# A change to a kernel

A Trainium2 kernel in raw Bass. Each change is traced through the code before it is run; then its result is given, and at the end why.

## The inputs

From the reference program:

~~~python
kernel_name = 'mk_seq_preln_d1_jaxref_r8_92be91'
_drawn_inputs = setup_inputs
def setup_inputs(seed: int=0):
    np.random.seed(seed)
    _w = jnp.asarray
    def _L0_attn_setup():
        import jax, jax.numpy as jnp
        import numpy as np
        B, L, D = (2, 256, 256)
        H, HK = (32, 8)
        HD = D // H
        W = 128
        key = jax.random.key(seed)
        ks = jax.random.split(key, 5)
        s = 1.0 / np.sqrt(D).astype(np.float32)
        return {'x': jax.random.normal(ks[0], (B, L, D), jnp.float32), 'wq': jax.random.normal(ks[1], (D, D), jnp.float32) * s, 'wk': jax.random.normal(ks[2], (D, HK * HD), jnp.float32) * s, 'wv': jax.random.normal(ks[3], (D, HK * HD), jnp.float32) * s, 'wo': jax.random.normal(ks[4], (D, D), jnp.float32) * s}
    _L0_attn_in = _L0_attn_setup()
    def _L0_ffn_setup():
        import jax, jax.numpy as jnp
        import numpy as np
        E, TOPK, H, I, NSH = (8, 2, 256, 640, 2)
        B, S = (2, 128)
        key = jax.random.key(seed)
        ks = jax.random.split(key, 8)
        sc = 0.02
        return {'x': jax.random.normal(ks[0], (B, S, H), dtype=jnp.float32), 'w_router': jax.random.normal(ks[1], (E, H), dtype=jnp.float32), 'wg': jax.random.normal(ks[2], (E, I, H), dtype=jnp.float32) * sc, 'wu': jax.random.normal(ks[3], (E, I, H), dtype=jnp.float32) * sc, 'wd': jax.random.normal(ks[4], (E, H, I), dtype=jnp.float32) * sc, 'sg': jax.random.normal(ks[5], (NSH, I, H), dtype=jnp.float32) * sc, 'su': jax.random.normal(ks[6], (NSH, I, H), dtype=jnp.float32) * sc, 'sd': jax.random.normal(ks[7], (NSH, H, I), dtype=jnp.float32) * sc}
    _L0_ffn_in = _L0_ffn_setup()
    _d = {'L0_attn_x': _L0_attn_in['x'], 'L0_attn_wq': _L0_attn_in['wq'], 'L0_attn_wk': _L0_attn_in['wk'], 'L0_attn_wv': _L0_attn_in['wv'], 'L0_attn_wo': _L0_attn_in['wo'], 'L0_ffn_w_router': _L0_ffn_in['w_router'], 'L0_ffn_wg': _L0_ffn_in['wg'], 'L0_ffn_wu': _L0_ffn_in['wu'], 'L0_ffn_wd': _L0_ffn_in['wd'], 'L0_ffn_sg': _L0_ffn_in['sg'], 'L0_ffn_su': _L0_ffn_in['su'], 'L0_ffn_sd': _L0_ffn_in['sd']}
    _x0 = _d['L0_attn_x']
    _d['L0_attn_x'] = jax.random.normal(jax.random.fold_in(jax.random.key(seed), 1), (2, 1024, 256), dtype=_x0.dtype)
    del _x0
    return _d
def setup_inputs(seed=0):
    import zlib
    import numpy as np
    out = dict(_drawn_inputs(seed))
    spreads = {}
    factors = {'L0_ffn_w_router': 3.41, 'L0_ffn_wg': 2.991, 'L0_ffn_wu': 2.963, 'L0_ffn_wd': 2.961}
    for name, (base, spread) in spreads.items():
        noise = np.random.default_rng([zlib.crc32(name.encode()), seed]).standard_normal(out[name].shape)
        drawn = base * np.exp(spread * noise) if base else spread * noise
        out[name] = jnp.asarray(drawn.astype(out[name].dtype))
    for name, factor in factors.items():
        out[name] = (out[name] * factor).astype(out[name].dtype)
    return out
~~~

## The kernel

This version passes the check below. Parts that the changes do not touch are left out, as marked.

~~~python
from contextlib import ExitStack
import numpy as np
import concourse.bass as bass
from concourse import mybir
P = 128
B, L, D = 2, 1024, 256
T = B * L
NT = T // P
H, KV, HD = 32, 8, 8
REP = H // KV
BAND = 128
E, TOPK, I, NSH = 8, 2, 640, 2
KD = D // P
KI = I // P
NC = 4
# ... lines 16 to 24 left out
TWO_ONES = 1.0 + 0x3F80 / 2.0 ** 23
# ... lines 26 to 31 left out
HALF = P // 2
# ... lines 33 to 49 left out
QC, KT = L // 512, L // P
# ... lines 51 to 57 left out
PLAIN, MIXED, MERGED = "plain", "mixed", "merged"
# ... lines 59 to 63 left out
UNIT = [(a, kt) for a in range(QP) for kt in range(KT)]
# ... lines 65 to 77 left out
EXPS = exponentials()
# ... lines 79 to 99 left out
ISSUE = issue_order()
# ... lines 101 to 108 left out
def slot_of_unit(k):
    a, kt = UNIT[k]
    if kt in plain_of(a):
        return 6 + plain_of(a).index(kt)
    return 3 * (a % 2) + (kt - 2 * a + 1)
SLOT = [slot_of_unit(k) for k in range(UNITS)]
def exps_of(k):
    a, kt = UNIT[k]
    if kt in plain_of(a):
        return EXPS.index((PLAIN, a, kt))
    return max(MERGED_AT[a], MIXED_AT[a])
def slots_written(e):
    kind, a, kt = EXPS[e]
# ... lines 122 to 143 left out
def masks_before(k):
    a, kt = UNIT[k]
    m = 3 + 4 * (a - 1)
    if kt in plain_of(a):
# ... lines 148 to 154 left out
TURN = {1: -1, 2: 6, 3: 13}
def turned(step, after):
# ... lines 157 to 162 stand in the diff
    shift_scr = nc.dram_tensor("shift_scr", [NG, SHIFT_ROWS, REP * KT, P], BF16).ap()
    w_scr = nc.dram_tensor("w_scr", [E * BLOCKS, P, 2, BW], F32).ap()
# ... lines 165 to 167 left out
    with ctx:
        def sb(name, shape, dt=F32):
            return ctx.enter_context(nc.sbuf_tensor(name, shape, dt))[tuple(slice(None) for _ in shape)]
        def sem(name):
            return ctx.enter_context(nc.semaphore(name))
# ... lines 173 to 205 left out
        before = sb("before", [P, P], BF16)
        onesb = sb("onesb", [P, P], BF16)
        exp_of_one = sb("exp_of_one", [P, 1])
        keep = sb("keep", [P, 2, P])
# ... lines 210 to 276 left out
        qst = carve(2 * REP // 2 * L // 2).bitcast(BF16).rearrange("p (s h q) -> p s h q", s=2, h=REP // 2)
        kst = carve(2 * L // 2).bitcast(BF16).rearrange("p (s k) -> p s k", s=2)
# ... lines 279 to 288 left out
        assert top[0] <= ARENA - QC * 512
# ... lines 290 to 296 left out
        gact = carve(2 * I).rearrange("p (s i) -> p s i", s=2)
# ... lines 298 to 304 stand in the diff
        qk_stored = [sem("qk_stored0"), sem("qk_stored1")]
        shift_stored, shift_in = sem("shift_stored"), sem("shift_in")
        m_in, m_scores, m_free, m_t, m_shift = (sem(n) for n in ("m_in", "m_scores", "m_free", "m_t", "m_shift"))
        m_step = sem("m_step")
        st_in = [sem("st_in0"), sem("st_in1")]
        s_ready, s_free, masked, p_free, acc_free = (sem(n) for n in ("s_ready", "s_free", "masked", "p_free", "acc_free"))
        x_ready = sem("x_ready")
        v_staged, merged, keep_ready = sem("v_staged"), sem("merged"), sem("keep_ready")
        o_stored = [sem("o_stored0"), sem("o_stored1")]
        c_in, c_oT, c_proj, c_xn, c_kept, c_tp = (sem(n) for n in ("c_in", "c_oT", "c_proj", "c_xn", "c_kept", "c_tp"))
        c_xT, c_xTc, c_lg, c_lsb = (sem(n) for n in ("c_xT", "c_xTc", "c_lg", "c_lsb"))
        r_exp, r_sel, r_rank, r_hot, r_table, r_tiles, r_index = (sem(n) for n in (
            "r_exp", "r_sel", "r_rank", "r_hot", "r_table", "r_tiles", "r_index"))
        w_raw, w_stored = [sem("w_raw0"), sem("w_raw1")], [sem("w_stored0"), sem("w_stored1")]
        w_hi, w_split, w_ready = sem("w_hi"), sem("w_split"), sem("w_ready")
        w_loaded = [sem(f"w_loaded{n}") for n in range(WSLOTS)]
        c_xlo, s_hi, s_split, e_xlo, e_hThi, r_pos, r_pos_hot, r_place = (sem(n) for n in (
            "c_xlo", "s_hi", "s_split", "e_xlo", "e_hThi", "r_pos", "r_pos_hot", "r_place"))
        s_gu, s_act, s_hid, s_down, s_out = (sem(n) for n in ("s_gu", "s_act", "s_hid", "s_down", "s_out"))
        e_in = [sem("e_in0"), sem("e_in1")]
        e_tx, e_xT, e_gu, e_act, e_hid, e_th, e_hT, e_mm, e_y = (sem(n) for n in (
            "e_tx", "e_xT", "e_gu", "e_act", "e_hid", "e_th", "e_hT", "e_mm", "e_y"))
        row_out = [sem(f"row_out{c}") for c in range(NC)]
        e_added = [sem("e_added0"), sem("e_added1")]
        y_free, now_ix = sem("y_free"), sem("now_ix")
        c_added = sem("c_added")
        shift_low, shift_high = sem("shift_low"), sem("shift_high")
        apart = sem("apart")
        ln_var, ln_sd = sem("ln_var"), sem("ln_sd")
        first_const, zero_ready, ident_ready, vaug_ready, qst_zero, qst_ones, ones_ready = (sem(n) for n in (
            "first_const", "zero_ready", "ident_ready", "vaug_ready", "qst_zero", "qst_ones", "ones_ready"))
        x_in = [sem(f"x_in{c}") for c in range(NC)]
        a_sq, a_norm, u_norm, u_top, u_root, u_row, u_flag = (sem(n) for n in (
            "a_sq", "a_norm", "u_norm", "u_top", "u_root", "u_row", "u_flag"))
        u_shift, u_step, a_normax = sem("u_shift"), sem("u_step"), sem("a_normax")
        band_ready = sem("band_ready")
        N_FIRST = 3
        N_CONST = 11
        A_LN = 2 * TPC + 1 + TPC - 1
        A_DVE = A_LN
        C_DVE = 4 + TPC + 2 * TPC + 1 + TPC - 1
        QK_STORE = 16 * 3
# ... lines 347 to 349 left out
        def wait_apart(eng, what, value):
            eng.wait_ge(what, value)
            eng.sem_inc(apart, 1)
        def layernorm(eng, src, dst, base, n0, xn_done, round_, sums=True):
# ... lines 354 to 358 left out
            for t in range(TPC):
                wait_apart(eng, dve_step, base + n0 + t + 1)
                nc.vector.bn_aggr(meanvar[:, t, :], stats[:, t, :]).then_inc(dve_step, 1)
                n += 1
            eng.wait_ge(dve_step, base + n)
            nc.vector.tensor_scalar(rstd[:, :], meanvar[:, :, 1], EPS, None, ALU.add).then_inc(ln_var, 1)
            eng.wait_ge(ln_sd, round_)
            nc.vector.reciprocal(rstd[:, :], rstd[:, :]).then_inc(dve_step, 1)
            n += 1
            eng.wait_ge(dve_step, base + n)
            for t in range(TPC):
                last = nc.vector.tensor_scalar(dst(t), src(t), meanvar[:, t, 0:1], rstd[:, t:t + 1],
# ... lines 371 to 373 left out
                    n += 1
# ... lines 375 to 384 stand in the diff
            return pairs
        q_rows = q_scr.rearrange("a n d (h l) -> a (n d h) l", l=L)
        def store_parts(eng, c):
            b, qc = divmod(c, QC)
            for m in range(3):
                eng.wait_ge(a_p2, c * 3 + m + 1)
                r0, r = (b * (H * HD) + m * P, P) if m < 2 else (b * (KV * HD), KV * HD)
                rows = (q_rows if m < 2 else k_scr)[:, r0:r0 + r, qc * CT:(qc + 1) * CT]
                eng.dma_start(rows.rearrange("a r t -> r a t"), parts[0:r, qc, m, :, :]).then_inc(qk_stored[qc], 16)
        @block.sync
        def _(sp):
            def load_rows(eng, t0, t1, c):
                eng.dma_start(xres[:, t0:t1, :], x[t0 * P:t1 * P, :].rearrange("(t p) d -> p t d", p=P)) \
# ... lines 398 to 407 left out
            sp.wait_ge(zero_ready, 1)
# ... lines 409 to 412 left out
            def load_all_products(n):
                for r in range(PARTS):
                    sp.dma_start(gqst[r * 24:(r + 1) * 24, :, :],
                                 q_scr[:, ds(n, 1)].rearrange("a o d x -> (o d) a x")).then_inc(m_in, 16)
                    sp.dma_start(gkst[r * 24:(r + 1) * 24, :],
                                 k_scr[r, ds(n * HD, HD), :].unsqueeze(1).to_broadcast([HD, PARTS, L])) \
                        .then_inc(m_in, 16)
            def load_stack(n, s):
                for half in range(2):
                    x0, r0 = half * (REP // 2 * L), half * HALF + FIRST_PART
                    for r, m in enumerate(PARTNERS):
                        sp.dma_start(qst[r0:r0 + m * HD, s, :, :],
                                     q_scr[0:m, ds(n, 1), :, x0:x0 + REP // 2 * L].rearrange("a o d x -> (o d) a x")) \
                            .then_inc(st_in[s], 16)
                        sp.dma_start(kst[r0:r0 + m * HD, s, :],
                                     k_scr[r, ds(n * HD, HD), :].unsqueeze(1).to_broadcast([HD, m, L])) \
# ... lines 429 to 431 left out
                store_parts(sp, c)
# ... lines 433 to 438 stand in the diff
            load_stack(1, 1)
            sp.wait_ge(shift_stored, 32 + FIRST)
            def load_shift(n, s, landed):
                for half in range(2):
                    r0, n0 = half * HALF + 1, half * (REP // 2 * KT)
                    sp.dma_start(qst[r0:r0 + SHIFT_ROWS, s, :, :],
                                 shift_scr[ds(n, 1), :, n0:n0 + REP // 2 * KT, :]
                                 .rearrange("o a (h t) q -> (o a) h (t q)", h=REP // 2)).then_inc(landed, 16)
            sp.wait_ge(u_flag, 1)
            with sp.If(sp.value_load(flag[0:1, 0:1], min_val=0, max_val=1) > 0):
                for qc in range(QC):
                    sp.wait_ge(qk_stored[qc], B * QK_STORE + FIRST)
                with sp.Fori(0, NG) as n:
                    sp.wait_ge(m_scores, n * (REP * KT) + FIRST)
# ... lines 453 to 457 left out
                sp.wait_ge(m_scores, NG * REP * KT + FIRST)
# ... lines 459 to 537 left out
            def store_rows(c):
                sp.wait_ge(s_out, c * TPC + TPC + FIRST)
                sp.dma_start(out[c * CT:(c + 1) * CT, :].rearrange("(t p) d -> p t d", p=P),
                             xres[:, c * TPC:(c + 1) * TPC, :]).then_inc(row_out[c], 16)
            for c in range(NC - 1):
                store_rows(c)
            sp.wait_ge(c_lsb, NC + FIRST)
            sp.wait_ge(c_kept, 16 * NC + FIRST)
            sp.wait_ge(r_table, TOPK)
# ... lines 547 to 554 stand in the diff
                tiles = sp.value_load(tile_end[0:1, e - WSLOTS:e - WSLOTS + 1], min_val=0, max_val=NTILE)
                sp.wait_ge(e_mm, tiles + FIRST)
                load_expert(e)
            pairs = sp.value_load(last_pairs[0:1, 0:1], min_val=LEAST_PAIRS - 2, max_val=NTILE // 2 - 2)
# ... lines 559 to 561 left out
        def _(pool):
            n = [0]
            def step(ins):
                n[0] += 1
                ins.then_inc(pool_step, 1)
                pool.wait_ge(pool_step, n[0])
            step(nc.gpsimd.memset(ident[:, :], 0.0))
            nc.gpsimd.affine_select(out=ident[:, :], in_=ident[:, :], compare_op=ALU.not_equal, fill=1.0, base=0,
                                    pattern=[[-1, P]], channel_multiplier=1).then_inc(ident_ready, 1)
            nc.gpsimd.memset(zero[:, :], 0.0).then_inc(zero_ready, 1)
            pool.wait_ge(zero_ready, 1)
# ... lines 573 to 575 left out
            for w, rows in enumerate((REP * HD, HD)):
                step(nc.gpsimd.affine_select(out=headsum[:, w, :], in_=headsum[:, w, :], compare_op=ALU.is_ge, fill=0.0,
                                             base=0, pattern=[[-rows, 32]], channel_multiplier=1))
                nc.gpsimd.affine_select(out=headsum[:, w, :], in_=headsum[:, w, :], compare_op=ALU.is_ge, fill=0.0,
                                        base=rows - 1, pattern=[[rows, 32]], channel_multiplier=-1) \
                    .then_inc(first_const, 1)
            nc.gpsimd.memset(ones_row[:, :], 1.0).then_inc(ones_ready, 1)
            step(nc.gpsimd.memset(before[:, :], 1.0))
            nc.gpsimd.affine_select(out=before[:, :], in_=before[:, :], compare_op=ALU.is_gt, fill=0.0, base=0,
                                    pattern=[[1, P]], channel_multiplier=-1).then_inc(const, 1)
            nc.gpsimd.memset(onesb[:, :], 1.0).then_inc(const, 1)
            nc.gpsimd.iota(steps[:, :], [[1, NTILE]], base=0, channel_multiplier=0,
                           allow_small_or_imprecise_dtypes=True).then_inc(const, 1)
            nc.gpsimd.memset(tile_first[:, :], 1.0).then_inc(const, 1)
            nc.gpsimd.iota(adds_before[:, :].rearrange("p (i a) -> p i a", a=2), [[16, NTILE // 2], [16, 2]], base=0,
                           channel_multiplier=0, allow_small_or_imprecise_dtypes=True).then_inc(const, 1)
            nc.gpsimd.iota(row_no[:, :], [[0, NTILE]], base=0, channel_multiplier=1,
                           allow_small_or_imprecise_dtypes=True).then_inc(const, 1)
            nc.gpsimd.iota(column[:, :], [[1, P]], base=0, channel_multiplier=0,
                           allow_small_or_imprecise_dtypes=True).then_inc(const, 1)
            nc.gpsimd.iota(token_less_T[:, :], [[P, NT]], base=-T, channel_multiplier=1,
                           allow_small_or_imprecise_dtypes=True).then_inc(const, 1)
            nc.gpsimd.iota(tile_starts[:, :], [[P, NTILE + 1]], base=0, channel_multiplier=0,
                           allow_small_or_imprecise_dtypes=True).then_inc(const, 1)
            for p in range(2):
                pool.wait_ge(e_added[p], 16)
            nc.gpsimd.iota(prio[:, :, :], [[0, NT], [-1, E]], base=E, channel_multiplier=0,
                           allow_small_or_imprecise_dtypes=True).then_inc(const, 1)
            pool.wait_ge(a_xn, 2)
# ... lines 605 to 617 stand in the diff
                                         base=(KT - 1) * P, pattern=[[-1, wide]], channel_multiplier=1))
# ... lines 619 to 629 stand in the diff
                    pattern=[[0, REP], [-1 if own else 1, P]], channel_multiplier=1 if own else -1).then_inc(masked, 1)
            def exp_done(n, e):
                wait_apart(pool, s_free, n * NEXP + (BUFS + e + 1))
            def mask_pair(n, a):
                left, right = slice(0, P), slice(P, QW)
                both, own = prob[:, SLOT[source_of(a)]], prob[:, SLOT[own_of(a)]]
# ... lines 636 to 651 left out
            def stage(dst, src, n):
                nc.gpsimd.tensor_copy(dst, src).then_inc(now_ix, 1)
# ... lines 654 to 693 left out
        def _(act):
# ... lines 695 to 698 left out
            def xT1_out(c):
                act.wait_ge(a_tp, c + 1)
                for k in range(KD if c else 1):
                    nc.scalar.copy(x1T[:, c % 2, k, :], ps[:, k, :]).then_inc(a_xT, 1)
            def first_parts(c, between):
# ... lines 704 to 706 left out
                def first(m):
                    act.wait_ge(a_proj, c * 3 + m + 1)
                    nc.scalar.copy(parts[0:rows(m), qc, m, 0, :], ps[0:rows(m), 2 + m, :]).then_inc(a_p0, 1)
# ... lines 710 to 714 left out
                def second(m):
                    act.wait_ge(a_rem, c * 3 + m + 1)
                    nc.scalar.copy(parts[0:rows(m), qc, m, 1, :], rem[0:rows(m), qc, m, :]).then_inc(a_p1, 1)
# ... lines 718 to 726 left out
            def values_out(c):
                b, qc = divmod(c, QC)
                act.wait_ge(vaug_ready, 1)
                act.wait_ge(a_v, c + 1)
                nc.scalar.copy(vaug[:, b * KV:(b + 1) * KV, qc * TPC:(qc + 1) * TPC, 0:HD],
                               ps[:, 5, 0:TPC * KV * HD].rearrange("p (t g d) -> p g t d", t=TPC, g=KV)).then_inc(a_vsb, 1)
# ... lines 733 to 739 stand in the diff
            for c in range(NC):
                first_parts(c, (lambda: xT1_out(c + 1)) if c + 1 < NC else (lambda: None))
# ... lines 742 to 746 left out
            act.wait_ge(const, N_CONST)
# ... lines 748 to 755 stand in the diff
                apart_by = (SLOT[k1] * REP * 2 + side1) * P - first
# ... lines 757 to 760 left out
            for n in range(NG):
                for e, (kind, a, kt) in enumerate(EXPS):
# ... lines 763 to 765 left out
                    if kind == MERGED:
# ... lines 767 to 770 left out
                    if kind == PLAIN:
# ... lines 772 to 784 left out
            def x2_out(c):
                act.wait_ge(c_tp, c + 1)
                for k in range(KD):
                    nc.scalar.copy(x2T[:, 0, k, ds(c * CT, CT)], ps[:, XT_BANK[c] + k, :]).then_inc(c_xT, 1)
                act.dma_start(xn_scr[ds(c * CT, CT), :].rearrange("(t p) d -> p t d", p=P), xnc if c else xnc_first) \
                    .then_inc(c_kept, 16)
            def shared(c):
                for q in range(STEPS):
# ... lines 793 to 797 left out
                    nc.scalar.copy(hsh[:, q % HR, 0, :], hsf[:, q % 2, :]).then_inc(s_hi, 1)
# ... lines 799 to 809 left out
            def xT_out(j, p):
                act.wait_ge(e_tx, j + 1)
                nc.scalar.copy(xsT[:, p, 0], ps[:, 7, 0:D].rearrange("p (k t) -> p k t", k=KD)).then_inc(e_xT, 1)
            def hT_out(j, p):
                act.wait_ge(e_th, j + 1)
                nc.scalar.copy(hidT[:, p, 0].rearrange("p k t -> p (k t)"),
                               ps[:, 4:6, :].rearrange("p b n -> p (b n)")[:, 0:I]).then_inc(e_hThi, 1)
            def gate(j, p):
                act.wait_ge(e_gu, j + 1)
# ... lines 819 to 826 stand in the diff
                    hT_out(j, p)
                    gate(j + 1, 1 - p)
                    xT_out(j + 2, p)
            act.wait_ge(r_tiles, 5)
            j = for_pairs(act, 1, pair) * 2 + 2
# ... lines 832 to 835 left out
        def _(dve):
            dve.sem_inc(m_free, 2)
            dve.sem_inc(a_p1, 3)
# ... lines 839 to 844 stand in the diff
                if 0 in tiles:
                    dve.wait_ge(x_in[c], 16 if c else 32)
# ... lines 847 to 854 left out
            def rows_out(c):
# ... lines 856 to 858 left out
                for t in range(TPC):
                    nc.vector.tensor_scalar(xn1[:, c % 2, t, :], rows_of(c, t), meanvar[:, t, 0:1], rstd[:, t:t + 1],
                                            ALU.subtract, ALU.mult).then_inc(a_xn if t == TPC - 1 else dve_step, 1)
            def last_parts(c, ahead):
# ... lines 863 to 873 left out
                def third(m):
                    r = rows(m)
                    dve.wait_ge(a_p1, c * 3 + (m + 1 + 3))
                    nc.vector.tensor_tensor(parts[0:r, qc, m, 2, :], rem[0:r, qc, m, :], parts[0:r, qc, m, 1, :],
                                            ALU.subtract).then_inc(a_p2, 1)
# ... lines 879 to 908 left out
            dve.wait_ge(a_p2, NC * 3)
            dve.wait_ge(const, N_CONST)
# ... lines 911 to 922 left out
            nc.vector.tensor_scalar(flag[0:1, :], norm_row[0:1, 4:5], -1.0, 1.0, ALU.mult, ALU.add).then_inc(u_flag, 1)
# ... lines 924 to 931 stand in the diff
                dve.wait_ge(band_ready, 1)
                with dve.Fori(0, NG) as g:
                    for q in range(REP * KT):
                        wait_apart(dve, m_scores, g * (REP * KT) + (q + 1) + FIRST)
                        w0 = (KT - 1 - q % KT) * P
                        nc.vector.tensor_tensor_reduce(
                            out=maxjunk[:, q % 2, :], in0=ps[:, 2 * (q % 2):2 * (q % 2) + 2, :].rearrange("p b n -> p (b n)"),
                            in1=bandmask[:, w0:w0 + L], scale=1.0, scalar=-3.0e38, op0=ALU.add, op1=ALU.max,
# ... lines 940 to 942 left out
                    nc.vector.tensor_scalar(shift[0:REP * KT, 0, :], ps[0:REP * KT, 7, 0:P], -1.0, None, ALU.mult) \
                        .then_inc(m_step, 1)
                    dve.wait_ge(m_step, g + 1)
                    nc.vector.scalar_tensor_tensor(out=shift[0:REP * KT, 1, :], in0=ps[0:REP * KT, 7, 0:P], scalar=-1.0,
                                                   in1=shift[0:REP * KT, 0, :], op0=ALU.mult, op1=ALU.subtract) \
# ... lines 948 to 965 left out
            def split(n, p, into, stored):
                hi, lo = into(p)
                dve.wait_ge(w_raw[p], n * 16 + 16)
                wait_apart(dve, w_stored[p], n * 16 + FIRST if stored is None else stored)
# ... lines 970 to 996 left out
            dve.wait_ge(keep_ready, 2)
# ... lines 998 to 1018 left out
            def add_first(half):
                dve.wait_ge(c_proj, half + 1 + FIRST)
# ... lines 1021 to 1116 left out
            def select_first():
                best(score, m1, first)
            def select_second():
                link(nc.vector.scalar_tensor_tensor(out=s2, in0=first, scalar=-4.0, in1=score, op0=ALU.mult, op1=ALU.add))
                best(s2, m2, second)
                link(nc.vector.tensor_tensor(sel, first, second, ALU.add))
                nc.vector.tensor_copy(selb[:, :, :], sel).then_inc(r_sel, 1)
            def weigh():
                link(nc.vector.tensor_tensor(wsum, m1, m2, ALU.add))
                link(nc.vector.reciprocal(wsum, wsum))
                link(nc.vector.tensor_tensor(w1, m1, wsum, ALU.mult))
                link(nc.vector.tensor_tensor(w2, m2, wsum, ALU.mult))
                for k, w in enumerate((w1, w2)):
                    link(nc.vector.tensor_copy(w_parts[:, k, 0, :], w))
                    link(nc.vector.tensor_tensor(w_parts[:, k, 1, :], w, w_parts[:, k, 0, :].bitcast(F32), ALU.subtract))
# ... lines 1132 to 1144 left out
            def count_rows_last():
                scan_rows(0, (4, 8))
                link(nc.vector.tensor_tensor(pre, scan[0], total, ALU.subtract))
# ... lines 1148 to 1154 left out
            def count_tiles_last():
                pair = [end0, end1]
                a = 0
                for sh in (1, 2, 4):
                    link(nc.vector.tensor_copy(pair[1 - a][:, 0:sh], pair[a][:, 0:sh]))
                    link(nc.vector.tensor_tensor(pair[1 - a][:, sh:E], pair[a][:, sh:E], pair[a][:, 0:E - sh], ALU.add))
                    a = 1 - a
                assert a == 1
                link(nc.vector.tensor_tensor(first_slot, ends, ntile, ALU.subtract))
                link(nc.vector.tensor_scalar(first_slot, first_slot, float(P), None, ALU.mult))
            def place():
                rank = ps[:, 6, 0:NT * E].rearrange("p (t e) -> p t e", t=NT)
                link(nc.vector.tensor_tensor(pre, pre, first_slot.unsqueeze(1).to_broadcast([P, NT, E]), ALU.add))
                nc.vector.tensor_tensor(pre, pre, rank, ALU.add).then_inc(r_place, 1)
                dve.wait_ge(r_place, 1)
                for slot, one in ((slot0, first), (slot1, second)):
                    link(nc.vector.tensor_tensor(eq, pre, one, ALU.mult))
                    link(nc.vector.reduce_sum(slot, eq, AX))
            def tiles_first():
                link(nc.vector.tensor_tensor(cmp, ends.unsqueeze(1).to_broadcast([P, NTILE, E]),
                                             steps[:, :].unsqueeze(2).to_broadcast([P, NTILE, E]), ALU.is_le))
                link(nc.vector.reduce_sum(tile_ef[:, :], cmp, AX))
                link(nc.vector.tensor_tensor(tile_first[:, 1:], tile_ef[:, 1:], tile_ef[:, 0:NTILE - 1], ALU.not_equal))
                nc.vector.scalar_tensor_tensor(out=tile_after[:, :], in0=tile_first[:, :], scalar=16.0, in1=adds_before[:, :],
                                               op0=ALU.mult, op1=ALU.add).then_inc(r_tiles, 1)
                link(nc.vector.tensor_scalar(tile_ef[:, :], tile_ef[:, :], float(E - 1), None, ALU.min))
                nc.vector.tensor_scalar(tile_need[:, :], tile_ef[:, :], 1.0, None, ALU.add).then_inc(r_tiles, 1)
                nc.vector.tensor_copy(tile_end[:, :], ends).then_inc(r_tiles, 1)
                link(nc.vector.tensor_scalar(slot_f[:, :], steps[:, :], 2.0, ends[:, E - 1:E], ALU.mult, ALU.is_lt))
                link(nc.vector.reduce_sum(pair_f, slot_f[:, :], AX))
                nc.vector.tensor_scalar(last_pairs[:, :], pair_f, -2.0, None, ALU.add).then_inc(r_tiles, 1)
# ... lines 1186 to 1203 left out
            def slot_values(k):
                hot = tile_hot[k]
                one = hot[:, :, 1, :].bitcast(F32)
                over_tiles = lambda v, n: v.unsqueeze(2).to_broadcast([P, NT, n])
                nc.vector.tensor_tensor(hot[:, :, 0, :], one, over_tiles(token_less_T[:, :], NTILE), ALU.mult)
                link(nc.vector.tensor_tensor(hot[:, :, 2, :], one, over_tiles(w_parts[:, k, 1, :].bitcast(F32), NTILE), ALU.mult))
                nc.vector.tensor_tensor(hot[:, :, 1, :], one, over_tiles(w_parts[:, k, 0, :].bitcast(F32), NTILE), ALU.mult) \
                    .then_inc(r_hot, 1)
            def place_rows(k):
                dve.wait_ge(r_pos, k + 1)
                nc.vector.tensor_tensor(pos_hot[k], column[:, :].unsqueeze(1).unsqueeze(1).to_broadcast([P, NT // TPC, TPC, P]),
                                        (slot0, slot1)[k].rearrange("p (a t) -> p a t", t=TPC).unsqueeze(3)
                                        .to_broadcast([P, NT // TPC, TPC, P]), ALU.is_equal) \
                    .then_inc(r_pos_hot, 1)
# ... lines 1218 to 1224 left out
                nc.vector.tensor_scalar(slot_to[:, :], slot_f[:, :], float(T), None, ALU.add).then_inc(r_index, 1)
                nc.vector.tensor_scalar(slot_from[:, :], ps[:, 6, 0:NTILE], float(T), None, ALU.add).then_inc(r_index, 1)
# ... lines 1227 to 1258 stand in the diff
            def up(j, p):
# ... lines 1260 to 1263 left out
            def xT_low(j, p):
                dve.wait_ge(e_xT, j + 1 + FIRST)
                nc.vector.tensor_tensor(xsT[:, p, 1], ps[:, 7, 0:D].rearrange("p (k t) -> p k t", k=KD),
                                        xsT[:, p, 0].bitcast(F32), ALU.subtract).then_inc(e_xlo, 1)
# ... lines 1268 to 1273 left out
            def y_out(j, p):
                dve.wait_ge(e_mm, j + 1 + FIRST)
                wait_apart(dve, y_free, j + 1)
# ... lines 1277 to 1284 stand in the diff
                    hT_low(j, p)
                    xT_low(j + 2, p)
                    up(j + 1, 1 - p)
                    y_out(j, p)
            j = for_pairs(dve, 1, routed_pair) * 2 + 2
# ... lines 1290 to 1295 left out
        def _(pe):
            def transpose_x(c):
                pe.wait_ge(a_xn, c + 1)
# ... lines 1299 to 1303 left out
            def idle_turns(bank, n):
                for _ in range(n):
                    nc.tensor.transpose(ps[:, bank, 0:P], ident[:, :], ident[:, :])
            pe.wait_ge(ident_ready, 1)
            idle_turns(7, 30)
# ... lines 1309 to 1321 stand in the diff
                    last.then_inc(a_proj, 1)
# ... lines 1323 to 1348 left out
            pe.wait_ge(ones_ready, 1)
            nc.tensor.matmul(ps[:, 7, 128:129], ones_row[0:1, :], norm_row[0:1, 5:6], start=True, stop=True) \
# ... lines 1351 to 1358 stand in the diff
                        for qt in range(KT):
                            q = h * KT + qt
                            pe.wait_ge(m_free, n * (REP * KT) + (q + 1))
                            for half in range(2):
                                last = nc.tensor.matmul(ps[:, 2 * (q % 2) + half, :], gqst[0:ROWS, h, qt * P:(qt + 1) * P],
                                                        gkst[0:ROWS, half * 512:(half + 1) * 512], start=True, stop=True)
                            last.then_inc(m_scores, 1)
                    pe.wait_ge(m_free, n * (REP * KT) + (REP * KT + 2))
                    pe.wait_ge(m_shift, n + FIRST)
                    nc.tensor.transpose(ps[0:REP * KT, 7, 0:P], rowmax[:, :], ident[:, :]).then_inc(m_t, 1)
                pe.wait_ge(m_shift, NG + FIRST)
                pe.wait_ge(shift_in, 64)
            def score(s, bank, half, place, qt, tiles, kt):
                r0 = half * HALF
# ... lines 1373 to 1376 left out
            def scores(n, s, turn, i):
# ... lines 1378 to 1381 left out
                kind, a, kt = EXPS[e]
# ... lines 1383 to 1390 left out
            def source(n, s, a, half):
# ... lines 1392 to 1400 left out
                score(s, X_BANK[a], half, *piece).then_inc(x_ready, 1)
            def values(n, s, k):
                a, kt = UNIT[k]
# ... lines 1404 to 1432 left out
            def turn_of(n, s, turn, t, before, after):
                products_of(n, s, turn, t, after)
                values_of(n, s, turn, t, before)
            def group(n, s, turn):
# ... lines 1437 to 1450 stand in the diff
            group(NG - 2, 0, NG // 2 - 1)
# ... lines 1452 to 1460 left out
            LAST_MERGE = max(t for t, (products, _) in enumerate(TURNS) if (QP - 1, 1) in products)
            last = (NG - 1, 1, NG // 2 - 1)
            for t in range(1, LAST_MERGE + 2):
                turn_of(*last, t, True, False)
# ... lines 1465 to 1536 left out
            def routed_xT(j, p, half):
                pe.wait_ge(e_in[p], half * 16 + 16)
                pe.wait_ge(e_xlo, j + FIRST)
                for k in range(KD):
                    last = nc.tensor.transpose(ps[:, 7, k * P:(k + 1) * P], xsb[:, p, k * P:(k + 1) * P], ident[:, :])
                last.then_inc(e_tx, 1)
# ... lines 1543 to 1585 left out
            def shared(c):
                pe.wait_ge(c_xT, (c + 1) * KD)
                for q in range(STEPS):
# ... lines 1589 to 1593 left out
                    for ahead in turned(step, 5):
                        pe.wait_ge(c_oT, ahead + 1)
                        pe.wait_ge(c_lsb, ahead + FIRST)
                        project(ahead, range(TPC))
# ... lines 1598 to 1603 left out
                    for ahead in turned(step, 7):
                        transpose_rows(ahead)
                    for ahead in turned(step, 9):
                        router(ahead)
                if c == NC - 1:
                    pe.wait_ge(r_tiles, 5)
# ... lines 1610 to 1621 stand in the diff
                slot_1, (slot_0, slot_2) = routed_rest(j, 0, lambda: slot_tile(j + 1), i + 1,
                                                       lambda: (slot_tile(j), slot_tile(j + 2)))
                routed_down(j, 0, slot_0)
                routed_up_first(j + 2, 0, slot_2)
                _, slot_3 = routed_rest(j + 1, 1, lambda: slot_2, i + 1, lambda: slot_tile(j + 3))
# ... lines 1627 to 1633 stand in the diff
            routed_down(j + 1, 1, slot_1)
_OUT = ((B, L, D), "float32")
# ... lines 1636 to 1661 left out
~~~

## The check

Each version is built for the chip and then run in the instruction-level simulator with its race detector on. The run must end, and the outputs must be finite and agree with the reference within bounds. A version can fail by a data race, a semaphore race, a deadlock, NaN or inf, wrong values, a read of memory that it has not written, or a refusal by the build. The simulator fills memory that was never written with NaN and refuses most reads of bytes that still belong to an earlier tile.

## Change 1, to the kernel above

~~~diff
--- before.py
+++ after.py
@@ -157,6 +157,7 @@
     return [c for c, x in TURN.items() if step == x + after]
 EXP_STEP, RANK_STEP, TABLE_STEPS = 23, 27, (36, 37)
 HOT = 3
+CONST_ROW = ((0, 0, L // 2), (0, L // 2, L), (1, 0, L))
 def build(nc, x, wq, wk, wv, wo, wr, wexp, wsh, out):
     q_scr = nc.dram_tensor("q_scr", [PARTS, NG, HD, REP * L], BF16).ap()
     k_scr = nc.dram_tensor("k_scr", [PARTS, NG * HD, L], BF16).ap()
@@ -298,7 +299,7 @@
         hid = carve(2 * I).rearrange("p (s i) -> p s i", s=2)
         ysb = carve(2 * D).rearrange("p (s d) -> p s d", s=2)
         ps = ctx.enter_context(nc.psum_tensor("ps", [P, 8, 512], F32))[:, :, :]
-        w_in, const = sem("w_in"), sem("const")
+        wq_in, w_in, const = sem("wq_in"), sem("w_in"), sem("const")
         dve_step, pool_step = sem("dve_step"), sem("pool_step")
         a_xn, a_tp, a_xT, a_proj, a_v, a_vsb = (sem(n) for n in ("a_xn", "a_tp", "a_xT", "a_proj", "a_v", "a_vsb"))
         a_p0, a_rem, a_p1, a_p2 = (sem(n) for n in ("a_p0", "a_rem", "a_p1", "a_p2"))
@@ -375,10 +376,14 @@
             last.then_inc(xn_done, 1)
             return n
         LEAST_PAIRS = TOPK * T // P // 2
-        def for_pairs(eng, ahead, body):
+        def for_pairs(eng, ahead, body, written_out=False):
             pairs = eng.value_load(last_pairs[0:1, 0:1], min_val=LEAST_PAIRS - 2, max_val=NTILE // 2 - 2)
-            with eng.Fori(0, LEAST_PAIRS - ahead) as i:
-                body(i)
+            if written_out:
+                for i in range(LEAST_PAIRS - ahead):
+                    body(i)
+            else:
+                with eng.Fori(0, LEAST_PAIRS - ahead) as i:
+                    body(i)
             with eng.Fori(LEAST_PAIRS - ahead, NTILE // 2 - ahead) as i:
                 with eng.If(pairs > i + (ahead - 2)):
                     body(i)
@@ -433,6 +438,7 @@
             for n in range(QC):
                 sp.wait_ge(qk_stored[n], QK_STORE + FIRST)
             sp.wait_ge(const, N_CONST)
+            sp.wait_ge(qst_ones, 32)
             load_stack(0, 0)
             for c in range(QC, NC):
                 store_parts(sp, c)
@@ -547,8 +553,8 @@
             sp.wait_ge(r_tiles, 5)
             for p in range(2):
                 sp.wait_ge(e_in[p], 16)
+            store_rows(NC - 1)
             load_expert(1)
-            store_rows(NC - 1)
             for e in range(2, WSLOTS):
                 load_expert(e)
             for e in range(WSLOTS, E):
@@ -605,13 +611,19 @@
             step(nc.gpsimd.memset(vaug[:, :, :, :], 0.0))
             nc.gpsimd.memset(vaug[:, :, :, HD:2 * HD], 1.0).then_inc(vaug_ready, 1)
             pool.wait_ge(vaug_ready, 1)
-            nc.gpsimd.memset(qst[:, :, :, :].bitcast(F32), 0.0).then_inc(qst_zero, 1)
             nc.gpsimd.memset(kst[:, :, :].bitcast(F32), TWO_ONES).then_inc(const, 1)
             pool.wait_ge(qst_zero, 1)
+            pool.wait_ge(const, N_CONST)
             for half in range(2):
-                nc.gpsimd.memset(qst[half * HALF:half * HALF + 1, :, :, :].bitcast(F32), TWO_ONES).then_inc(qst_ones, 1)
-                pool.wait_ge(qst_ones, half + 1)
-            pool.wait_ge(a_p2, NC * 3 - 1)
+                pool.dma_start(qst[half * HALF:half * HALF + 1, :, :, :], kst[8 + 2 * half:10 + 2 * half, :, :]) \
+                    .then_inc(qst_ones, 16)
+            pool.wait_ge(a_xn, NC)
+            for side, own in enumerate((True, False)):
+                step(nc.gpsimd.memset(keep[:, side, :], 1.0))
+                nc.gpsimd.affine_select(out=keep[:, side, :], in_=keep[:, side, :], compare_op=ALU.is_ge if own else ALU.is_gt, fill=0.0,
+                                        base=0, pattern=[[-1 if own else 1, P]], channel_multiplier=1 if own else -1) \
+                    .then_inc(keep_ready, 1)
+            pool.wait_ge(shift_low, 3)
             wide = (2 * KT - 1) * P
             step(nc.gpsimd.memset(bandmask[:, :], MASKED))
             step(nc.gpsimd.affine_select(out=bandmask[:, :], in_=bandmask[:, :], compare_op=ALU.is_gt, fill=0.0,
@@ -619,11 +631,6 @@
             nc.gpsimd.affine_select(out=bandmask[:, :], in_=bandmask[:, :], compare_op=ALU.is_ge, fill=0.0,
                                     base=BAND - (KT - 1) * P, pattern=[[1, wide]], channel_multiplier=-1) \
                 .then_inc(band_ready, 1)
-            for side, own in enumerate((True, False)):
-                step(nc.gpsimd.memset(keep[:, side, :], 1.0))
-                nc.gpsimd.affine_select(out=keep[:, side, :], in_=keep[:, side, :], compare_op=ALU.is_ge if own else ALU.is_gt, fill=0.0,
-                                        base=0, pattern=[[-1 if own else 1, P]], channel_multiplier=1 if own else -1) \
-                    .then_inc(keep_ready, 1)
             def keep_part(dst, src, own):
                 nc.gpsimd.affine_select(
                     out=dst, in_=src, compare_op=ALU.is_ge if own else ALU.is_gt, fill=0.0, base=0,
@@ -733,7 +740,7 @@
             act.dma_start(xres[:, TPC // 2:TPC, :], x[TPC // 2 * P:TPC * P, :].rearrange("(t p) d -> p t d", p=P)) \
                 .then_inc(x_in[0], 16)
             for dst, w in ((wq_sb, wq), (wk_sb, wk), (wv_sb, wv), (wo_sb, wo), (wr_sb, wr)):
-                act.dma_start(dst, w.rearrange("(k p) n -> p k n", p=P)).then_inc(w_in, 16)
+                act.dma_start(dst, w.rearrange("(k p) n -> p k n", p=P)).then_inc(wq_in if w is wq else w_in, 16)
             root(1)
             xT1_out(0)
             root(2)
@@ -748,8 +755,8 @@
             act.wait_ge(ones_ready, 1)
             nc.scalar.activation(exp_of_one[0:1, :], ones_row[0:1, 0:1], ACT.Exp)
             act.wait_ge(u_shift, 1)
-            for s in range(2):
-                nc.scalar.copy(kst[HALF:HALF + 1, s, :], ps[HALF:HALF + 1, 7, 128:129].to_broadcast([1, L])) \
+            for s, k0, k1 in CONST_ROW:
+                nc.scalar.copy(kst[HALF:HALF + 1, s, k0:k1], ps[HALF:HALF + 1, 7, 128:129].to_broadcast([1, k1 - k0])) \
                     .then_inc(shift_high, 1)
             def probs_of(k0, side0, k1, side1):
                 first = (SLOT[k0] * REP * 2 + side0) * P
@@ -819,8 +826,8 @@
                 nc.scalar.activation(gact[:, p, :], ps[:, 0:3, :].rearrange("p b n -> p (b n)")[:, 0:I], ACT.Silu) \
                     .then_inc(e_act, 1)
             xT_out(0, 0)
+            xT_out(1, 1)
             gate(0, 0)
-            xT_out(1, 1)
             def pair(i):
                 for p in range(2):
                     j = i * 2 + p
@@ -839,6 +846,7 @@
             dve.sem_inc(acc_free, 2)
             dve.sem_inc(y_free, 1)
             nc.vector.memset(squares[KV * HD:P, :, 2, :], 0.0).then_inc(first_const, 1)
+            nc.vector.memset(qst[:, :, :, :].bitcast(F32), 0.0).then_inc(qst_zero, 1)
             def rows_of(c, t):
                 return xres[:, c * TPC + t, :]
             def row_stats(c, tiles):
@@ -924,8 +932,9 @@
             nc.vector.scalar_tensor_tensor(out=norm_row[0:1, 5:6], in0=norm_row[0:1, 3:4], scalar=-1.0 / SCALE,
                                            in1=norm_row[0:1, 4:5], op0=ALU.mult, op1=ALU.mult).then_inc(u_flag, 1)
             dve.wait_ge(u_shift, 1)
-            for s in range(2):
-                nc.vector.tensor_copy(kst[0:1, s, :], ps[0:1, 7, 128:129].to_broadcast([1, L])).then_inc(shift_low, 1)
+            for s, k0, k1 in CONST_ROW:
+                nc.vector.tensor_copy(kst[0:1, s, k0:k1], ps[0:1, 7, 128:129].to_broadcast([1, k1 - k0])) \
+                    .then_inc(shift_low, 1)
             base = NC * A_DVE
             dve.wait_ge(u_flag, 2)
             with dve.If(dve.value_load(flag[0:1, 0:1], min_val=0, max_val=1) > 0):
@@ -1227,32 +1236,33 @@
             def routing(step):
                 if step == 24:
                     score_all()
+                    select_first()
                 if step == 25:
-                    select_first()
+                    select_second()
                 if step == 26:
-                    select_second()
+                    weigh()
                 if step == 27:
-                    weigh()
                     count_rows_first()
+                    count_rows_last()
                 if step == 28:
-                    count_rows_last()
                     count_tiles_first()
+                    count_tiles_last()
                 if step == 29:
-                    count_tiles_last()
+                    tiles_first()
                 if step == 30:
-                    tiles_first()
+                    place()
                 if step == 31:
-                    place()
-                if step == 32:
                     slot_rows(0)
                     tiles_last()
+                if step == 32:
+                    slot_values(0)
                 if step == 33:
-                    slot_values(0)
+                    place_rows(0)
                 if step == 34:
-                    place_rows(0)
                     slot_rows(1)
                 if step == 35:
                     slot_values(1)
+                if step == 36:
                     place_rows(1)
                 if step == 37:
                     slot_table()
@@ -1277,8 +1287,8 @@
                 nc.vector.tensor_scalar(ysb[:, p, :], ps[:, 6, 0:D], slot_w[:, ds(j, 1)], None, ALU.mult).then_inc(e_y, 1)
             for c in range(NC):
                 shared(c, routing)
+            xT_low(1, 1)
             up(0, 0)
-            xT_low(1, 1)
             def routed_pair(i):
                 for p in range(2):
                     j = i * 2 + p
@@ -1309,13 +1319,15 @@
             transpose_x(0)
             idle_turns(7, 4)
             pe.wait_ge(first_const, N_FIRST)
-            pe.wait_ge(w_in, 16 * 5)
+            pe.wait_ge(wq_in, 16)
             for c in range(NC):
                 pe.wait_ge(a_xT, c * KD + KD)
                 for m in range(3):
                     w = wq_sb[:, :, m * P:(m + 1) * P] if m < 2 else wk_sb
                     r = P if m < 2 else KV * HD
                     pe.wait_ge(a_p1, c * 3 + (m + 1))
+                    if c == 0 and m == 2:
+                        pe.wait_ge(w_in, 16 * 4)
                     for k in range(KD):
                         last = nc.tensor.matmul(ps[0:r, 2 + m, :], w[:, k, :], x1T[:, c % 2, k, :],
                                                 start=(k == 0), stop=(k == KD - 1))
@@ -1351,8 +1363,8 @@
                 .then_inc(u_shift, 1)
             pe.wait_ge(a_p2, NC * 3)
             with pe.If(pe.value_load(flag[0:1, 0:1], min_val=0, max_val=1) > 0):
-                pe.wait_ge(shift_low, 2)
-                pe.wait_ge(shift_high, 2)
+                pe.wait_ge(shift_low, 3)
+                pe.wait_ge(shift_high, 3)
                 with pe.Fori(0, NG) as n:
                     pe.wait_ge(m_in, n * STACK_IN + STACK_IN)
                     for h in range(REP):
@@ -1437,14 +1449,18 @@
                 for t in range(1, len(TURNS)):
                     turn_of(n, s, turn, t, True, True)
                 turn_of(n + 1, 1 - s, turn + s, 0, True, True)
-            pe.wait_ge(qst_ones, 2)
-            pe.wait_ge(shift_low, 1)
-            pe.wait_ge(shift_high, 1)
+            pe.wait_ge(qst_ones, 32)
             for i in range(AHEAD):
+                kind, _, kt = EXPS[ISSUE[i]]
+                assert kind == PLAIN
+                pe.wait_ge(shift_low, 1 if kt < KT // 2 else 2)
+                pe.wait_ge(shift_high, 1 if kt < KT // 2 else 2)
                 scores(0, 0, 0, i)
-            turn_of(0, 0, 0, 0, False, True)
             pe.wait_ge(shift_low, 2)
             pe.wait_ge(shift_high, 2)
+            turn_of(0, 0, 0, 0, False, True)
+            pe.wait_ge(shift_low, 3)
+            pe.wait_ge(shift_high, 3)
             with pe.Fori(0, NG // 2 - 1) as it:
                 group(it * 2, 0, it)
                 group(it * 2 + 1, 1, it)
@@ -1610,12 +1626,13 @@
                     routed_xT(0, 0, 0)
                 shared_down(c, STEPS - 2)
                 shared_down(c, STEPS - 1)
+                if c == NC - 1:
+                    routed_xT(1, 1, 0)
             for c in range(NC):
                 shared(c)
             slot = slot_tile(0)
             routed_up_first(0, 0, slot, later=False)
             routed_up(0, slot, PIECES[1:]).then_inc(e_gu, 1)
-            routed_xT(1, 1, 0)
             routed_up_first(1, 1, slot_tile(1))
             def pair_of_tiles(i):
                 j = i * 2
@@ -1627,7 +1644,7 @@
                 routed_down(j + 1, 1, slot_1)
                 routed_up_first(j + 3, 1, slot_3)
             pe.wait_ge(s_out, NC * TPC + FIRST)
-            j = for_pairs(pe, 1, pair_of_tiles) * 2 + 2
+            j = for_pairs(pe, 1, pair_of_tiles, True) * 2 + 2
             slot_1, slot_0 = routed_rest(j, 0, lambda: slot_tile(j + 1), None, lambda: slot_tile(j))
             routed_down(j, 0, slot_0)
             routed_hT(j + 1, 1)
~~~

### Trace

1. The diff, in order.
   - `CONST_ROW` is new: three spans, (s0, 0:512), (s0, 512:1024), (s1, 0:1024).
   - Semaphore `wq_in` is new.
   - `for_pairs` gains a Python-unrolled form.
   - SP waits `qst_ones` 32 before `load_stack(0, 0)`, and `store_rows(NC - 1)` moves before `load_expert(1)`.
   - Pool drops its `qst` memset, fills the ones rows by DMA from `kst`, builds `keep` earlier, and builds `bandmask` after `shift_low` 3.
   - ACT splits its weight semaphores, writes row 64 of `kst` in three copies, and swaps `xT_out(1, 1)` with `gate(0, 0)`.
   - DVE zeroes `qst` at its start, writes row 0 of `kst` in three copies, moves routing steps, and puts `xT_low(1, 1)` before `up(0, 0)`.
   - PE changes its weight waits, shift waits and `qst_ones` value, issues `routed_xT(1, 1, 0)` earlier, and unrolls 15 pairs.

2. Ones rows: do the sizes agree? `qst` is carved as 2048 words, which is 4096 bf16, with s=2, h=2, q=1024. The destination `qst[half*64:half*64+1]` is 4096 elements. The source `kst[8+2*half:10+2*half]` is 2×2×1024 = 4096. The shapes are unequal, yet the unchanged load to `gqst` also pairs a 24-row destination with `(o d) a x` from DRAM, so equal totals in different splits already build. Both sides are bf16, so there is no cast. In each AP partitions step only through dim 0. `TWO_ONES` has bits 0x3F803F80, two bf16 ones.

3. Is the source written before the DMA and stable during it? Pool increments `const` for `before`, `onesb`, `steps`, `tile_first`, `adds_before`, `row_no`, `column`, `token_less_T` and `tile_starts` (9), `prio` (10), and the `kst` memset (11). `pool.wait_ge(const, N_CONST)` with 11 therefore covers the memset and cannot block on a later instruction. `load_stack` may overwrite rows 8 to 11, but SP first waits `qst_ones` 32, both DMAs complete. `load_stack(1, 1)` is later on SP. The `CONST_ROW` writes touch only rows 0 and 64.

4. Who orders the DVE zeroing with the ones and the loads? DVE increments `qst_zero` on the memset, and `pool.wait_ge(qst_zero, 1)` precedes the DMA. SP then follows through `qst_ones`, and PE waits 32 too. Could a buffer live at the start share those bytes? Previously the write came after `a_xn` 2, while chunks 2 and 3 still used the projection weights, `x1T` and `parts`, so an overlap with those would already be a conflict. An overlap with something used only before that, such as `zero`, is decided in omitted lines.

5. Cycle check: `qst_ones` needs `e_added` 16 for both, whose zero DMAs follow `pool.wait_ge(zero_ready, 1)`, ahead of the `e_added` waits in Pool order. It also needs `a_xn` 2 from DVE, whose printed start has no dependence on the stacks. SP is not a prerequisite that remains behind the wait.

6. `keep` and `bandmask`. `pool.wait_ge(a_xn, NC)` is met by four DVE chunks. `shift_low` 3 is incremented by DVE before its `If` with `band_ready`, so that is no cycle. DVE waited for `a_p2` 12 before, so this is stronger than the removed `NC * 3 - 1`. `keep_ready` no longer implies the mask is finished, but the printed reader of `bandmask` waits `band_ready`. `bandmask`'s placement is in omitted lines.

7. Weights. DMAs give `wq_in` 16 and `w_in` 4×16 = 64. Products m=0,1 read `wq_sb` after `wq_in`; m=2 reads `wk_sb` after `w_in` 64, at c=0. `wv`, `wo` and `wr` reads follow on PE. A hidden wait for 80 would hang; none is printed.

8. Shift rows. DVE and ACT each add three, in program order. Value 1 gives s0 keys 0 to 511, which are kt 0 to 3; value 2 gives kt 4 to 7; 3 gives s1. The first `AHEAD` scores select 1 or 2 by kt and assert PLAIN. `turn_of(0, 0, 0, 0, ...)` follows 2; `group` follows 3. The `If` branch waits 3. Does bank 7 suffer? DVE reads quadrant 0 and ACT quadrant 2. The earlier code also ran its first scores with one copy from bank 7 outstanding, so those banks had to avoid it; the count of outstanding copies is now two, of the same bank. The contents of `EXPS` and `ISSUE` are omitted.

9. Routing keeps the order of its functions. `select_second` issues `r_sel` at 25 while PE ranks at 27; `count_rows_first` remains at 27. `place` moves 31 to 30, still after the row count and before tables at 36 and 37. `place_rows(1)` moves to 36 and PE's second table is 37. Could PE at 37 wait on a DVE step needing PE 37? The old `r_sel` at DVE 26 for PE 27 had the same one-step distance. `slot_table` remains at 37. `select_first` now directly follows `score_all`; its final wait is not printed, while `select_first`, `weigh` and the tile counting use `link`.

10. SP tail: `store_rows(3)` waits all `s_out`. Shared work on PE ends before any use of expert 1, and `routed_xT(1, 1, 0)` uses only `xsb` and `ident`. Both `e_in` waits precede it already. No cycle appears.

11. `routed_xT(1, 1, 0)` waits `e_in[1]` 16 and `e_xlo` 1+FIRST, so tile 0's bank 7 reads are over. That needs `xT_out(0, 0)`, which ACT does after its shared loop, and `xT_low(0, 0)`, which must sit in DVE's omitted shared body. PE has issued both last `shared_down` calls first, so DVE is not starved. ACT then does `xT_out(1, 1)` (e_tx 2), DVE `xT_low(1, 1)` (e_xT 2+FIRST), then `gate` and `up` after `e_gu`. PE's `routed_up(0)` does not wait for those in reverse: tile 1's transpose is already issued. Counts run in tile order, so e_tx 1, 2 and e_xlo 1, 2 hold.

12. Unrolling: LEAST_PAIRS = 2×2048/128/2 = 16, so i = 0..14 in Python. At i=0, j=0 and tile loads reach 3; at i=7, j=14; at i=14, j=28, with the dynamic part starting at 15. `slot_tile` already takes integers 0 and 1, and `i + 1` is 1..15, never None or zero. About 45 more register loads are emitted on PE. Whether registers are recycled is not printed, and the Trainium skill does not say.

13. Weighing: no certain fault follows from printed lines. The riskiest new access is the Pool DMA out of `kst` rows 8 to 11, closed by `sp.wait_ge(qst_ones, 32)`; next come the early `qst` zeroing over possible aliases and the registers of the unrolled loop. The forecast is a pass.

Verdict before the run: it passes the check (chance of passing: 77 in 100).

### Result

The version passed the check. It also gave the right result on a Trainium2 chip.

## Why change 1 passed

A near version failed with a data race:

~~~text
RaceCondition: Single-core race (core 0)
WRITE(arena_50) without proper synchronization with prior op WRITE(arena_50) which is Pool instruction #30, but this WRITE is only synchronized with Pool instructions through #29.
Prior Instruction I-834 :  PL Memset wait:S[vaug_ready]>=1 out=[dt.float32@arena_50_set+23680:[[29952, 128], [1, 1024]]] mode=Const constant=1065369472  update:S[kst_ones]++1
Current Instruction I-3572 : DVE TensorCopy wait:S[u_shift]>=1 out=[dt.bfloat16@arena_50_set+47360:[[59904, 1], [1, 512]]] in=[dt.float32@ps_set+3712:[[4096, 1], [0, 512]]]  update:S[shift_low]++1
~~~

From that version to this one:

~~~diff
--- before.py
+++ after.py
@@ -333,6 +333,6 @@
         apart = sem("apart")
         ln_var, ln_sd = sem("ln_var"), sem("ln_sd")
-        first_const, zero_ready, ident_ready, vaug_ready, qst_zero, kst_ones, qst_ones, ones_ready = (sem(n) for n in (
-            "first_const", "zero_ready", "ident_ready", "vaug_ready", "qst_zero", "kst_ones", "qst_ones", "ones_ready"))
+        first_const, zero_ready, ident_ready, vaug_ready, qst_zero, qst_ones, ones_ready = (sem(n) for n in (
+            "first_const", "zero_ready", "ident_ready", "vaug_ready", "qst_zero", "qst_ones", "ones_ready"))
         x_in = [sem(f"x_in{c}") for c in range(NC)]
         a_sq, a_norm, u_norm, u_top, u_root, u_row, u_flag = (sem(n) for n in (
@@ -341,5 +341,5 @@
         band_ready = sem("band_ready")
         N_FIRST = 3
-        N_CONST = 10
+        N_CONST = 11
         A_LN = 2 * TPC + 1 + TPC - 1
         A_DVE = A_LN
@@ -612,7 +612,7 @@
             nc.gpsimd.memset(vaug[:, :, :, HD:2 * HD], 1.0).then_inc(vaug_ready, 1)
             pool.wait_ge(vaug_ready, 1)
-            nc.gpsimd.memset(kst[:, :, :].bitcast(F32), TWO_ONES).then_inc(kst_ones, 1)
+            nc.gpsimd.memset(kst[:, :, :].bitcast(F32), TWO_ONES).then_inc(const, 1)
             pool.wait_ge(qst_zero, 1)
-            pool.wait_ge(kst_ones, 1)
+            pool.wait_ge(const, N_CONST)
             for half in range(2):
                 pool.dma_start(qst[half * HALF:half * HALF + 1, :, :, :], kst[8 + 2 * half:10 + 2 * half, :, :]) \
~~~

The place most exposed is rows 0 and 64 of `kst`. Pool's `nc.gpsimd.memset(kst[:, :, :].bitcast(F32), TWO_ONES)` fills every row, and DVE and ACT later overwrite those two through `CONST_ROW`.

In the near version the memset incremented `kst_ones`, whose only wait in the lines shown is Pool's own, and `N_CONST` was 10. DVE's `dve.wait_ge(const, N_CONST)` was then met without the memset. The message names that pair: Pool Memset I-834 with `S[kst_ones]++1`, instruction #30, against DVE TensorCopy I-3572 on row 0, columns 0 to 511, synchronized only through #29. ACT's copy to row 64 likely had the same gap; the message does not name it.

Here the memset does `.then_inc(const, 1)` and `N_CONST` is 11: nine increments from `before` to `tile_starts`, `prio` tenth, `kst` eleventh. `dve.wait_ge(const, N_CONST)` and `act.wait_ge(const, N_CONST)` both stand before their copies. The kernel before the change had this same protection.

The rule comes from the message and the code: an overwrite on another engine needs a wait that cannot be met before the earlier write is complete. Pool's own wait on `kst_ones` does not order DVE, which before its copies to `kst` waits for nothing that follows it.

The trace in hindsight. Step 3 comes closest: its count of 11 is right and shows the memset counted in `const`. It uses that only for Pool's DMA, and "touch only rows 0 and 64" does not ask what orders those writes after a memset that covers both rows. Step 13 likewise closes a different access.

Step 12 is false in "About 45 more register loads": each pair names four `slot_tile` calls, so 15 pairs give 60 against 4, or 56 more if each is called once and makes one load.

Steps 4, 5, 6, 8, 9, 11 and 12 lean in part on left-out lines. The pass settles for the simulator the aliasing under the early `qst` zeroing, the bank 7 copies, the hidden waits and the register doubt; the chip run gave right results.

To carry over. When a buffer-wide fill is signalled on a different semaphore, list every engine that later overwrites part of that buffer and check that each waits for a count that cannot be reached before the fill is complete, not just the engine that issued the fill.
